# A change to a kernel

A Trainium2 kernel in raw Bass. Each change is traced through the code before it is run; then its result is given, and at the end why.

## The inputs

From the reference program:

~~~python
kernel_name = 'mk_adaln_d1_jaxref_r8_9651f8'
~~~

The reference program's inputs, by name, type and shape:

~~~text
L0_attn_x: float32 [16, 256, 128]
L0_attn_Wq: float32 [128, 128]
L0_attn_bq: float32 [128]
L0_attn_Wk: float32 [128, 128]
L0_attn_bk: float32 [128]
L0_attn_Wv: float32 [128, 128]
L0_attn_bv: float32 [128]
L0_attn_Wo: float32 [128, 128]
L0_attn_bo: float32 [128]
L0_attn_W1: float32 [128, 512]
L0_attn_b1: float32 [512]
L0_attn_W2: float32 [512, 128]
L0_attn_b2: float32 [128]
L0_attn_g1: float32 [128]
L0_attn_beta1: float32 [128]
L0_attn_g2: float32 [128]
L0_attn_beta2: float32 [128]
L0_ffn_W_r: float32 [128, 128]
L0_ffn_W_k: float32 [128, 128]
L0_ffn_W_v: float32 [128, 128]
L0_ffn_mu_r: float32 [128]
L0_ffn_mu_k: float32 [128]
L0_c: float32 [16, 128]
L0_wmod: float32 [128, 768]
~~~

## The kernel

This version passes the check below. Parts that the changes do not touch are left out, as marked.

~~~python
from contextlib import ExitStack
import numpy as np
import concourse.bass as bass
from concourse import mybir
F32 = mybir.dt.float32
BF16 = mybir.dt.bfloat16
ALU = mybir.AluOpType
ACT = mybir.ActivationFunctionType
S, L, D = 16, 256, 128
NC = L // 128
H, DH = 16, 8
FF = 4
# ... lines 13 to 22 stand in the diff
            return ctx.enter_context(nc.sbuf_tensor(name, shape, dt))
        def sem(name):
            return ctx.enter_context(nc.semaphore(name))
        banks = [ctx.enter_context(nc.psum_tensor(f"bank{i}", [128, 512], F32)) for i in range(8)]
        kqvo = sb("kqvo", [128, 4, D])
        wk, wq, wv, wo = (kqvo[:, i, :] for i in range(4))
        w12 = sb("w12", [128, 2, FF * 128])
        w1, w2 = w12[:, 0, :], w12[:, 1, :].rearrange("p (f d) -> p f d", f=FF)
        mix_w = sb("mix_w", [128, 3, D])
        wrT, wkT, wvT = (mix_w[:, i, :] for i in range(3))
        cols = sb("cols", [128, COLS])
        wmod = sb("wmod", [128, 6 * D])
        ident = sb("ident", [128, 128])
        ones = sb("ones", [128, 1])
        headmask = sb("headmask", [128, H, DH])
        power = sb("power", [128, NC])
# ... lines 39 to 41 left out
        b1_cols = sb("b1_cols", [128, FF])
        beta1_b2 = sb("beta1_b2", [128, 1])
# ... lines 44 to 48 left out
        modT = sb("modT", [128, KINDS, S])
# ... lines 50 to 58 left out
        high = [sb(f"high{i}", [3, D], BF16) for i in range(2)]
# ... lines 60 to 67 stand in the diff
        k_sb = sb("k_sb", [128, NC, D])
# ... lines 69 to 74 left out
        ksum = a_sb[:, D:D + 1]
        kv_raw = sb("kv_raw", [128, D])
# ... lines 77 to 81 left out
        ny = sb("ny", [128, NC, D])
        x1T = sb("x1T", [128, L])
        hid = sb("hid", [128, FF, L])
        z1 = sb("z1", [128, NC, D])
        xb = sb("xb", [128, NC, D])
        x2 = [sb(f"x2_{p}", [128, NC, D]) for p in range(2)]
        n3 = sb("n3", [128, NC, D])
        keepT = sb("keepT", [128, 2, L])
        mixT = sb("mixT", [128, 2, L])
# ... lines 91 to 99 stand in the diff
        vare = {n: sb(f"vare_{n}", [128, NC]) for n in NORMS}
        rstd = {n: sb(f"rstd_{n}", [128, NC]) for n in NORMS}
        x_in = [sem(f"x_in{i}") for i in range(3)]
        cols_loaded, kq_loaded = sem("cols_loaded"), sem("kq_loaded")
# ... lines 104 to 112 stand in the diff
        cols_mm, bv_mm, bias_mm, b1_mm = map(sem, ("cols_mm", "bv_mm", "bias_mm", "b1_mm"))
        bq_ok, b1_ok = sem("bq_ok"), sem("b1_ok")
        parts, cols_ok, bv_ok = sem("parts"), sem("cols_ok"), sem("bv_ok")
        gate_ok, shift_cols = sem("gate_ok"), sem("shift_cols")
# ... lines 117 to 119 left out
        (hT_ok, x1T_ok, expk_ok, expq_ok, attT_ok, hida_ok, hidb_ok, keep_ok, a_ok, tanh_ok, reluk_ok, ksq_ok) = map(
            sem, ("hT_ok x1T_ok expk_ok expq_ok attT_ok hida_ok hidb_ok keep_ok a_ok tanh_ok reluk_ok "
                 "ksq_ok").split())
        (n1_ok, ny_ok, n3_ok, k_ok, q_ok, wvm_ok, kvr_ok, den_ok, rden_ok, att_ok, z1_ok, x2_ok, mix_ok,
         prod_ok) = map(sem, ("n1_ok ny_ok n3_ok k_ok q_ok wvm_ok kvr_ok den_ok rden_ok att_ok z1_ok x2_ok mix_ok "
# ... lines 125 to 131 stand in the diff
        x_dram = a["x"].rearrange("s (c p) d -> p (s c) d", p=128)
        out_dram = out.rearrange("s (c p) d -> s p c d", p=128)
# ... lines 134 to 145 stand in the diff
            count = min(count, most)
            if count > 0:
                eng.wait_ge(signal, count)
        block = ctx.enter_context(nc.Block())
        @block.sync
        def _(sp):
            sp.dma_start(x_all[:, 0:NC, :], x_dram[:, 0:NC, :]).then_inc(x_in[0], 16)
            sp.dma_start(wmod[:, 0:2 * D], a["wmod"][:, 0:2 * D]).then_inc(wmod_loaded[0], 16)
            sp.dma_start(kqvo[:, 0:2, :], a["kqvo"][:, 0:2, :]).then_inc(kq_loaded, 16)
            sp.dma_start(kqvo[:, 2:4, :], a["kqvo"][:, 2:4, :]).then_inc(wvo_loaded, 16)
            sp.dma_start(x_all[:, NC:4 * NC, :], x_dram[:, NC:4 * NC, :]).then_inc(x_in[1], 16)
            sp.dma_start(wmod[:, 2 * D:], a["wmod"][:, 2 * D:]).then_inc(wmod_loaded[1], 16)
# ... lines 158 to 199 stand in the diff
            act.wait_ge(const_dve, 2)
            nc.scalar.activation(table_load[:, :], neg1[:, :], ACT.Tanh)
            act.dma_start(bias3[:, :], a["bk"].rearrange("(a d) -> a d", a=1).broadcast_to([3, D])).then_inc(bias_loaded, 16)
            act.wait_ge(cols_loaded, 16)
            nc.scalar.activation(tanh_c[:, :], cols[:, 0:S], ACT.Tanh, scale=0.5).then_inc(tanh_c_ok, 1)
            act.dma_start(mix_w[:, :, :], a["mix_w"]).then_inc(mix_loaded, 16)
# ... lines 206 to 211 stand in the diff
                    need(act, y_mm, sa - 1)
                    need(act, hT_mm, sa + 1)
                    nc.scalar.activation(hT[t % 2][:, :], banks[0][:, 0:L], ACT.Identity, scale=mod_col(CA, sa),
                                         bias=mod_col(SABO, sa)).then_inc(hT_ok, 1)
                if live(t - 2):
                    need(act, x1T_mm, sd + 1)
                    nc.scalar.activation(x1T[:, :], banks[7][:, 0:L], ACT.Identity, scale=cols[:, G1:G1 + 1],
                                         bias=beta1_b2[:, :]).then_inc(x1T_ok, 1)
                if live(t - 4):
                    need(act, mix_ok, sc)
# ... lines 222 to 232 stand in the diff
                    if t == 0:
# ... lines 234 to 260 left out
                if live(t - 4):
# ... lines 262 to 267 left out
                    nc.scalar.activation(tanh_r[:, :, :], chunked(banks[4]), ACT.Tanh, scale=0.5).then_inc(tanh_ok, 1)
                if t == 1:
                    act.wait_ge(gates_turned, 1)
# ... lines 271 to 278 stand in the diff
            nc.gpsimd.memset(headmask[:, :, :], 1.0).then_inc(const_pool, 1)
# ... lines 280 to 289 left out
            def norm_scale(name, count):
                need(pool, mv_ok[name], count)
                nc.gpsimd.tensor_tensor(vare[name][:, :], mv[name][:, :, 1], eps[:, :], ALU.add).then_inc(vare_ok[name], 1)
# ... lines 293 to 308 stand in the diff
                    nc.gpsimd.tensor_tensor(k_pair[:, :], k_sb[:, 0, :], k_sb[:, 1, :], ALU.add).then_inc(pair_ok, 1)
                y_first = t == S
                if y_first:
                    norm_scale("ny", sb_ + 1)
                if live(t - 3):
                    norm_scale("n3", sp_ + 1)
                if live(t):
                    need(pool, a_ok, sa + 1)
                    nc.gpsimd.tensor_tensor(kvs[:, D:D + H], headmask[:, :, 0], ksum.broadcast_to([128, H]),
                                            ALU.mult).then_inc(s16_ok, 1)
                if live(t - 1) and not y_first:
                    norm_scale("ny", sb_ + 1)
                if live(t):
                    need(pool, kvr_ok, sa + 1)
                    nc.gpsimd.tensor_tensor(kvs[:, 0:D], kv_raw[:, :], headmask[:, :, :].rearrange("p h d -> p (h d)"),
# ... lines 324 to 341 stand in the diff
            nc.vector.memset(ones[:, :], 1.0).then_inc(const_dve, 1)
            nc.vector.memset(neg1[:, :], -1.0).then_inc(const_dve, 1)
            nc.vector.memset(ones3[:, :], 0.0).then_inc(const_dve, 1)
            nc.vector.memset(eps[:, :], EPS_LN).then_inc(const_dve, 1)
# ... lines 346 to 349 left out
            def norm_stats(name, source):
                for c in range(NC):
                    ins = nc.vector.bn_stats(stats[name][:, c, :], source(c))
                ins.then_inc(stats_ok[name], 1)
            def norm_mv(name, count=None):
                if count is not None:
                    dve.wait_ge(const_dve, 1)
                    need(dve, stats_ok[name], count)
                for c in range(NC):
                    ins = nc.vector.bn_aggr(mv[name][:, c, :], stats[name][:, c, :])
                ins.then_inc(mv_ok[name], 1)
# ... lines 361 to 419 left out
            def shift_columns():
                dve.wait_ge(cols_ok, 2)
                for i in range(2):
                    mu = cols[:, MU + i:MU + i + 1]
                    nc.vector.tensor_scalar(modT[:, FIRST + i, :], modT[:, SB, :], mu, None, ALU.mult)
                    last = nc.vector.tensor_scalar(modT[:, MOVE + i, :], modT[:, CB, :], mu, None, ALU.mult)
                last.then_inc(shift_cols, 1)
                dve.wait_ge(shift_cols, 1)
                nc.vector.tensor_tensor(modT[:, KEEP:KEEP + 2, :], modT[:, CB:CB + 1, :].broadcast_to([128, 2, S]),
                                        modT[:, MOVE:MOVE + 2, :], ALU.subtract).then_inc(shift_cols, 1)
            def take_n3(t):
# ... lines 431 to 463 stand in the diff
                y = chunked(banks[1])
                z = chunked(banks[6])
                x2_p = x2[(t - 3) % 2]
                step_end(t - 1)
                def q_elu():
# ... lines 469 to 478 stand in the diff
                        last = nc.vector.tensor_tensor(att[:, c, :].rearrange("p (h d) -> p h d", h=H),
                                                       u[:, c, 0:D].rearrange("p (h d) -> p h d", h=H),
                                                       rden[:, c, :].unsqueeze(2).broadcast_to([128, H, DH]), ALU.mult)
                    last.then_inc(att_ok, 1)
# ... lines 483 to 499 left out
                if live(t - 1):
                    need(dve, den_ok, sb_ + 1)
# ... lines 502 to 516 stand in the diff
                    need(dve, expk_ok, sa + 1)
# ... lines 518 to 530 stand in the diff
                    norm_stats("n3", lambda c: x2_p[:, c, :])
                    if y_first:
                        norm_mv("ny", sb_ + 1)
                if t == 1:
# ... lines 535 to 548 stand in the diff
                    next_n1()
# ... lines 550 to 553 left out
                if live(t - 1) and not y_first:
                    norm_mv("ny", sb_ + 1)
                if t == 1:
# ... lines 557 to 569 stand in the diff
                if t == 1:
                    dve.wait_ge(b1_mm, 1)
# ... lines 572 to 578 stand in the diff
            def keep_warm(count):
                for _ in range(count):
                    nc.tensor.matmul(banks[7][:, 0:128], warm[:, :], warm[:, :], start=True, stop=True)
# ... lines 582 to 613 left out
            def transpose_in(bank, tile, signal):
                for c in range(NC):
                    last = nc.tensor.transpose(bank[:, c * 128:(c + 1) * 128], tile[:, c, :], ident[:, :])
                last.then_inc(signal, 1)
# ... lines 618 to 620 left out
            def feed_forward_out(f0, f1):
                for f in range(f0, f1):
                    for c in range(NC):
                        last = nc.tensor.matmul(banks[6][:, c * D:(c + 1) * D], hid[:, f, c * 128:(c + 1) * 128], w2[:, f, :],
                                                start=False, stop=(f == FF - 1 and c == NC - 1))
                return last
            def n3_transposes(t):
                sc = t - 4
                need(pe, n3_ok, sc + 1)
                need(pe, mix_ok, sc)
                transpose_in(banks[2], n3, h2T_mm)
            def mix_products(t):
                sc = t - 4
                if live(t - 4):
                    if sc == 0:
                        pe.wait_ge(mix_loaded, 16)
                    need(pe, attT_ok, sc + 4)
                    need(pe, mixk_ok, sc + 1)
                    nc.tensor.matmul(banks[0][:, 0:L], wkT, mixT[:, 1, :], start=True, stop=True).then_inc(kk_mm, 1)
                    need(pe, mix_ok, sc + 1)
                    need(pe, k_ok, sc + 5)
                    for c in range(NC):
                        last = nc.tensor.matmul(banks[4][:, c * D:(c + 1) * D], mixT[:, 0, c * 128:(c + 1) * 128], wrT,
                                                start=True, stop=True)
                    last.then_inc(r_mm, 1)
            def step(t):
# ... lines 647 to 667 left out
                if live(t - 2):
                    need(pe, ny_ok, sd + 1)
                    need(pe, hida_ok, sd)
                    transpose_in(banks[7], ny, x1T_mm)
# ... lines 672 to 683 stand in the diff
                    need(pe, q_ok, sb_ + 1)
                    need(pe, ny_ok, sb_)
                    for c in range(NC):
                        last = nc.tensor.matmul(banks[1][:, c * (D + H):(c + 1) * (D + H)], qT[:, c * 128:(c + 1) * 128],
# ... lines 688 to 736 left out
                if live(t):
                    need(pe, pair_ok, sa + 1)
                    nc.tensor.matmul(banks[3][:, D:D + 1], k_pair[:, :], ones[:, :], start=True, stop=True).then_inc(aks_mm, 1)
                    if t == 0:
                        keep_warm(2)
                if t == 1:
# ... lines 743 to 749 stand in the diff
                        need(pe, hida_ok, sd + 1)
# ... lines 751 to 754 left out
                if live(t):
                    need(pe, a_ok, sa + 1)
                    need(pe, wvm_ok, sa + 1)
# ... lines 758 to 781 stand in the diff
    nc = bacc.Bacc("TRN2", target_bir_lowering=False, num_devices=1)
    attn = {n: inputs[f"L0_attn_{n}"] for n in ("x", "Wq", "bq", "Wk", "bk", "Wv", "bv", "Wo", "bo", "W1", "b1", "W2", "b2",
# ... lines 784 to 804 left out
    scratch = {"bv": nc.dram_tensor("bv_rows_dram", (S, D), F32, kind="Internal").ap(),
               "rows": nc.dram_tensor("mod_rows_dram", (S, 3, D), F32, kind="Internal").ap()}
# ... lines 807 to 809 left out
~~~

## The check

Each version is built for the chip and then run in the instruction-level simulator with its race detector on. The run must end, and the outputs must be finite and agree with the reference within bounds. A version can fail by a data race, a semaphore race, a deadlock, NaN or inf, wrong values, a read of memory that it has not written, or a refusal by the build. The simulator fills memory that was never written with NaN and refuses most reads of bytes that still belong to an earlier tile.

## Change 1, to the kernel above

~~~diff
--- before.py
+++ after.py
@@ -13,10 +13,14 @@
 EPS_ATTN = 1e-6
 EPS_LN = 1e-5
 WARM = 8
-STEPS_DEEP = 4
+MIX_AT = 8
 G1, BETA1, MU, B1, BQ, B2, G2, BETA2, BO, COLS = (S + i for i in (0, 1, 2, 4, 8, 9, 10, 11, 12, 15))
 CA, CB, SA, SB, MOVE, KEEP, FIRST, SABO, KINDS = 0, 1, 2, 3, 4, 6, 8, 10, 11
 G_ROW, GB_ROW, GATE_ROW = range(3)
+R_W, K_W = range(2)
+BV_PARTS = ((0, 2), (2, 8), (8, 16))
+GM_PARTS = ((0, 2), (2, 6), (6, 11), (11, 16))
+LAST = S - 1
 def build(nc, a, out, scratch):
     with ExitStack() as ctx:
         def sb(name, shape, dt=F32):
@@ -60,8 +64,8 @@
         rest = sb("rest", [3, D])
         bias_parts = sb("bias_parts", [128, D], BF16)
         x_all = sb("x_all", [128, S * NC, D])
-        bv_row = [sb(f"bv_row{p}", [128, D]) for p in range(2)]
-        gm_rows = [sb(f"gm_rows{p}", [128, 3, D]) for p in range(2)]
+        bv_row = sb("bv_row", [128, S, D])
+        gm_rows = sb("gm_rows", [128, S, 3, D])
         n1 = [sb(f"n1_{p}", [128, NC, D]) for p in range(2)]
         hT = [sb(f"hT{p}", [128, L]) for p in range(2)]
         exp_k = sb("exp_k", [128, NC, D])
@@ -91,9 +95,16 @@
         tanh_r = sb("tanh_r", [128, NC, D])
         relu_k = sb("relu_k", [128, L])
         ksqT = sb("ksqT", [128, L])
-        wv_gate = sb("wv_gate", [128, D])
+        wv_gate = [sb(f"wv_gate{p}", [128, D]) for p in range(4)]
         prod = sb("prod", [128, NC, D])
-        out_sb = sb("out_sb", [128, NC, D])
+        out_sb = [sb(f"out_sb{p}", [128, NC, D]) for p in range(2)]
+        xb_last = sb("xb_last", [128, NC, D])
+        mix_now = sb("mix_now", [128, 2, D])
+        mix_prev = sb("mix_prev", [128, 2, D])
+        h2 = [sb(f"h2_{p}", [128, 1 + L]) for p in range(2)]
+        shift_n3 = sb("shift_n3", [128, NC])
+        relu_last, ksq_last = sb("relu_last", [128, L]), sb("ksq_last", [128, L])
+        tanh_last, prod_last, out_last = (sb(n, [128, NC, D]) for n in ("tanh_last", "prod_last", "out_last"))
         NORMS = ("n1", "ny", "z", "n3")
         stats = {n: sb(f"stats_{n}", [128, NC, 6]) for n in NORMS}
         mv = {n: sb(f"mv_{n}", [128, NC, 2]) for n in NORMS}
@@ -104,9 +115,10 @@
         wmod_loaded = [sem(f"wmod_loaded{i}") for i in range(2)]
         wvo_loaded, w12_loaded, mix_loaded = map(sem, ("wvo_loaded", "w12_loaded", "mix_loaded"))
         bv_loaded, bias_loaded, bv_stored, rows_stored = map(sem, ("bv_loaded", "bias_loaded", "bv_stored", "rows_stored"))
-        bv_in = [sem(f"bv_in{p}") for p in range(2)]
-        gm_in = [sem(f"gm_in{p}") for p in range(2)]
-        stored = sem("stored")
+        bv_in = [sem(f"bv_in{i}") for i in range(len(BV_PARTS))]
+        gm_in = [sem(f"gm_in{i}") for i in range(len(GM_PARTS))]
+        stored = [sem(f"stored{p}") for p in range(2)]
+        stored_last = [sem(f"stored_last{c}") for c in range(NC)]
         const_pool, const_dve = sem("const_pool"), sem("const_dve")
         tanh_c_ok, silu_ok = sem("tanh_c_ok"), sem("silu_ok")
         warm_ok, gates_turned, rows_ok = sem("warm_ok"), sem("gates_turned"), sem("rows_ok")
@@ -125,7 +137,12 @@
                               "prod_ok").split())
         stats_ok = {n: sem(f"stats_ok_{n}") for n in NORMS}
         mv_ok = {n: sem(f"mv_ok_{n}") for n in NORMS}
-        mixk_ok, last_ok = sem("mixk_ok"), sem("last_ok")
+        mixk_ok, keepk_ok = sem("mixk_ok"), sem("keepk_ok")
+        hid_last, vare_last, shift_ok, mixw_ok = map(sem, ("hid_last", "vare_last", "shift_ok", "mixw_ok"))
+        x2_last, n3_last, z_last, h2T_last, kk_last, r_last, v_last, h2_ok, relu_last_ok, ksq_last_ok, tanh_last_ok, \
+            prod_last_ok, out_last_ok = ([sem(f"{n}{c}") for c in range(NC)] for n in (
+                "x2_last n3_last z_last h2T_last kk_last r_last v_last h2_ok relu_last_ok ksq_last_ok tanh_last_ok "
+                "prod_last_ok out_last_ok").split())
         s16_ok, kv_ok, xb_ok, wvg_ok, out_ok, pair_ok = map(sem, "s16_ok kv_ok xb_ok wvg_ok out_ok pair_ok".split())
         vare_ok = {n: sem(f"vare_ok_{n}") for n in NORMS}
         rstd_ok = {n: sem(f"rstd_ok_{n}") for n in NORMS}
@@ -134,12 +151,16 @@
         def chunked(bank):
             return bank[:, 0:NC * D].rearrange("p (c d) -> p c d", c=NC)
         def steps(step):
-            for t in range(S + STEPS_DEEP):
+            for t in range(S + 1):
                 step(t)
         def live(s):
             return 0 <= s < S
         def draining(t):
             return t >= S
+        def part_of(parts, s):
+            return next(i for i, (first, end) in enumerate(parts) if first <= s < end)
+        def gate_tile(s):
+            return wv_gate[s % 4]
         def hidden_bank(t):
             return banks[3] if draining(t) else banks[6]
         def need(eng, signal, count, most=S):
@@ -158,42 +179,34 @@
             sp.wait_ge(bv_ok, 1)
             sp.dma_start(scratch["bv"], bv_rows[:, :]).then_inc(bv_stored, 16)
             sp.wait_ge(bv_stored, 16)
-            def load_bv(t):
-                if not live(t):
-                    return
-                s, p = t, t % 2
-                need(sp, kvr_ok, s - 1)
-                sp.dma_start(bv_row[p][:, :], scratch["bv"][s:s + 1, :].broadcast_to([128, D])).then_inc(bv_in[p], 16)
-            def load_gm(t):
-                if not live(t):
-                    return
-                s, p = t, t % 2
-                need(sp, wvg_ok, s - 1)
-                sp.dma_start(gm_rows[p][:, :, :],
-                             scratch["rows"][s:s + 1, :, :].broadcast_to([128, 3, D])).then_inc(gm_in[p], 16)
-            def store(t):
-                if not live(t):
-                    return
-                s = t
-                need(sp, out_ok, s + 1)
-                if s == S - 1:
-                    sp.dma_start(out_dram[s, :, 0, :], out_sb[:, 0, :]).then_inc(stored, 16)
-                else:
-                    sp.dma_start(out_dram[s:s + 1, :, :, :].squeeze(0), out_sb[:, :, :]).then_inc(stored, 16)
+            def load_bv(i):
+                first, end = BV_PARTS[i]
+                sp.dma_start(bv_row[:, first:end, :],
+                             scratch["bv"][first:end, :].unsqueeze(0).broadcast_to([128, end - first, D])).then_inc(bv_in[i], 16)
+            def load_gm(i):
+                first, end = GM_PARTS[i]
+                sp.dma_start(gm_rows[:, first:end, :, :],
+                             scratch["rows"][first:end, :, :].unsqueeze(0).broadcast_to([128, end - first, 3, D])).then_inc(
+                                 gm_in[i], 16)
             load_bv(0)
+            sp.dma_start(w12[:, :, :], a["w12"]).then_inc(w12_loaded, 16)
             load_bv(1)
-            sp.dma_start(w12[:, :, :], a["w12"]).then_inc(w12_loaded, 16)
             sp.dma_start(x_all[:, 4 * NC:, :], x_dram[:, 4 * NC:, :]).then_inc(x_in[2], 16)
+            load_bv(2)
             sp.wait_ge(rows_ok, 1)
             sp.dma_start(scratch["rows"], mod_rows[:, :, :]).then_inc(rows_stored, 16)
             sp.wait_ge(rows_stored, 16)
-            def step(t):
-                if t > 0:
-                    load_bv(t + 1)
-                load_gm(t - 2)
-                store(t - 4)
-            steps(step)
-            sp.wait_ge(stored, 16 * (S + 1))
+            for i in range(len(GM_PARTS)):
+                load_gm(i)
+            for s in range(LAST):
+                sp.wait_ge(out_ok, s + 1)
+                sp.dma_start(out_dram[s, :, :, :], out_sb[s % 2][:, :, :]).then_inc(stored[s % 2], 16)
+            sp.wait_ge(out_last_ok[0], 1)
+            sp.dma_start(out_dram[LAST, :, 0, :], out_last[:, 0, :]).then_inc(stored_last[0], 16)
+            sp.wait_ge(stored[0], 16 * (S // 2))
+            sp.wait_ge(stored[1], 16 * (S // 2 - 1))
+            for c in range(NC):
+                sp.wait_ge(stored_last[c], 16)
         @block.scalar
         def _(act):
             act.dma_start(cols[:, :], a["cols"]).then_inc(cols_loaded, 16)
@@ -206,6 +219,11 @@
             act.wait_ge(cols_ok, 1)
             def mod_col(kind, s):
                 return modT[:, kind, s:s + 1]
+            def keep_first(s):
+                nc.scalar.activation(keepT[:, :, 0:1], modT[:, FIRST:FIRST + 2, s:s + 1], ACT.Copy)
+            def keep(i, s):
+                nc.scalar.activation(keepT[:, i, 1:L], banks[2][:, 0:L - 1], ACT.Identity, scale=mod_col(KEEP + i, s),
+                                     bias=mod_col(SB, s)).then_inc((keep_ok, keepk_ok)[i], 1)
             def step(t):
                 sa, sb_, sd, sc = t, t - 1, t - 2, t - 4
                 if live(t):
@@ -222,11 +240,9 @@
                     need(act, h2T_mm, sc + 1)
                     if sc == 0:
                         act.wait_ge(shift_cols, 2)
-                    nc.scalar.activation(keepT[:, :, 0:1], modT[:, FIRST:FIRST + 2, sc:sc + 1], ACT.Copy)
-                    for i in range(2):
-                        last = nc.scalar.activation(keepT[:, i, 1:L], banks[2][:, 0:L - 1], ACT.Identity,
-                                                    scale=mod_col(KEEP + i, sc), bias=mod_col(SB, sc))
-                    last.then_inc(keep_ok, 1)
+                    keep_first(sc)
+                    keep(K_W, sc)
+                    keep(R_W, sc)
                 if live(t):
                     need(act, k_mm, sa + 1)
                     nc.scalar.activation(exp_k[:, :, :], chunked(banks[4]), ACT.Exp, bias=neg1[:, :]).then_inc(expk_ok, 1)
@@ -271,8 +287,65 @@
                     nc.scalar.activation(mod_rows[:, :, :], banks[2][0:S, D:4 * D].rearrange("p (k d) -> p k d", k=3),
                                          ACT.Copy).then_inc(rows_ok, 1)
             steps(step)
-            act.wait_ge(last_ok, 2)
-            act.dma_start(out_dram[S - 1, :, 1, :], out_sb[:, 1, :]).then_inc(stored, 16)
+            def squared_relu(bank, relu, square, part, relu_signal, signal, count):
+                nc.scalar.activation(relu[:, part], bank[:, part], ACT.Relu).then_inc(relu_signal, 1)
+                act.wait_ge(relu_signal, count)
+                nc.scalar.activation(square[:, part], relu[:, part], ACT.Square).then_inc(signal, 1)
+            s13, s14 = LAST - 2, LAST - 1
+            whole, c0, c1 = slice(0, L), slice(0, 128), slice(128, L)
+            act.wait_ge(mix_ok, s13)
+            keep_first(s13)
+            act.wait_ge(x1T_mm, S)
+            nc.scalar.activation(x1T[:, :], banks[7][:, 0:L], ACT.Identity, scale=cols[:, G1:G1 + 1],
+                                 bias=beta1_b2[:, :]).then_inc(x1T_ok, 1)
+            act.wait_ge(h2T_mm, s13 + 1)
+            keep(K_W, s13)
+            act.wait_ge(w1a_mm, S)
+            for f in range(FF):
+                if f == 2:
+                    act.wait_ge(w1b_mm, S)
+                bank = banks[3] if f >= 2 else banks[7]
+                nc.scalar.activation(hid[:, f, :], bank[:, f % 2 * L:(f % 2 + 1) * L], ACT.Relu,
+                                     bias=b1_cols[:, f:f + 1]).then_inc(hid_last, 1)
+            keep(R_W, s13)
+            act.wait_ge(shift_ok, 1)
+            for c in range(NC):
+                last = nc.scalar.activation(n3[:, c, :], x2[s14 % 2][:, c, :], ACT.Identity, scale=rstd["n3"][:, c:c + 1],
+                                            bias=shift_n3[:, c:c + 1])
+            last.then_inc(n3_ok, 1)
+            act.wait_ge(kk_mm, s13 + 1)
+            squared_relu(banks[0], relu_k, ksqT, whole, reluk_ok, ksq_ok, s13 + 1)
+            act.wait_ge(h2T_mm, s14 + 1)
+            nc.scalar.activation(h2[0][:, 1:1 + L], banks[2][:, 0:L], ACT.Identity, scale=mod_col(CB, s14),
+                                 bias=mod_col(SB, s14)).then_inc(h2_ok[0], 1)
+            act.wait_ge(r_mm, s13 + 1)
+            act.wait_ge(prod_ok, s13)
+            nc.scalar.activation(tanh_r[:, :, :], chunked(banks[4]), ACT.Tanh, scale=0.5).then_inc(tanh_ok, 1)
+            def h2_of_last(c):
+                act.wait_ge(h2T_last[c], 1)
+                nc.scalar.activation(h2[1][:, 1 + c * 128:1 + (c + 1) * 128], banks[(7, 3)[c]][:, 0:128], ACT.Identity,
+                                     scale=mod_col(CB, LAST), bias=mod_col(SB, LAST)).then_inc(h2_ok[1], 1)
+            def squared_relu_of_last(c):
+                act.wait_ge(kk_last[c], 1)
+                squared_relu(banks[(0, 2)[c]], relu_last, ksq_last, (c0, c1)[c], relu_last_ok[c], ksq_last_ok[c], 1)
+            def tanh_of_last(c):
+                act.wait_ge(r_last[c], 1)
+                nc.scalar.activation(tanh_last[:, c, :], banks[(4, 1)[c]][:, c * D:(c + 1) * D], ACT.Tanh,
+                                     scale=0.5).then_inc(tanh_last_ok[c], 1)
+            h2_of_last(0)
+            act.wait_ge(kk_mm, s14 + 1)
+            act.wait_ge(v_mm, s13 + 1)
+            squared_relu(banks[0], relu_k, ksqT, whole, reluk_ok, ksq_ok, s14 + 1)
+            h2_of_last(1)
+            act.wait_ge(r_mm, s14 + 1)
+            act.wait_ge(prod_ok, s14)
+            nc.scalar.activation(tanh_r[:, :, :], chunked(banks[4]), ACT.Tanh, scale=0.5).then_inc(tanh_ok, 1)
+            squared_relu_of_last(0)
+            tanh_of_last(0)
+            squared_relu_of_last(1)
+            tanh_of_last(1)
+            act.wait_ge(out_last_ok[1], 1)
+            act.dma_start(out_dram[LAST, :, 1, :], out_last[:, 1, :]).then_inc(stored_last[1], 16)
         @block.gpsimd
         def _(pool):
             nc.gpsimd.memset(ident[:, :], 0.0).then_inc(const_pool, 1)
@@ -293,16 +366,31 @@
                 need(pool, vare_ok[name], count)
                 nc.gpsimd.tensor_tensor(rstd[name][:, :], vare[name][:, :], power[:, :], ALU.pow).then_inc(rstd_ok[name], 1)
             norm_scale("n1", 1)
+            def gate_weights(s):
+                need(pool, v_mm, s - 3)
+                pool.wait_ge(gm_in[part_of(GM_PARTS, s)], 16)
+                nc.gpsimd.tensor_tensor(gate_tile(s)[:, :], wvT, gm_rows[:, s, GATE_ROW, :], ALU.mult).then_inc(wvg_ok, 1)
+            def x_plus_shift(s, tile):
+                pool.wait_ge(gm_in[part_of(GM_PARTS, s)], 16)
+                nc.gpsimd.tensor_tensor(tile[:, :, :], x_all[:, NC * s:NC * (s + 1), :],
+                                        gm_rows[:, s, GB_ROW:GB_ROW + 1, :].broadcast_to([128, NC, D]),
+                                        ALU.add).then_inc(xb_ok, 1)
+            def take_out(s):
+                need(pool, stored[s % 2], 16 * (s // 2))
+                need(pool, prod_ok, s + 1)
+                nc.gpsimd.tensor_tensor(out_sb[s % 2][:, :, :], x2[s % 2][:, :, :], prod[:, :, :], ALU.add).then_inc(out_ok, 1)
             def step(t):
                 sa, sb_, sd, sp_, sc = t, t - 1, t - 2, t - 3, t - 4
                 if live(t + 1):
                     norm_scale("n1", sa + 2)
                 if live(t - 4):
-                    need(pool, v_mm, sc)
                     if sc == 0:
                         pool.wait_ge(mix_loaded, 16)
-                    nc.gpsimd.tensor_tensor(wv_gate[:, :], wvT, gm_rows[t % 2][:, GATE_ROW, :],
-                                            ALU.mult).then_inc(wvg_ok, 1)
+                    gate_weights(sc)
+                if t == S:
+                    x_plus_shift(LAST, xb_last)
+                    for s in range(LAST - 2, S):
+                        gate_weights(s)
                 if live(t):
                     need(pool, aks_mm, sa)
                     need(pool, k_ok, sa + 1)
@@ -324,18 +412,35 @@
                                             ALU.mult).then_inc(kv_ok, 1)
                 if live(t - 2):
                     need(pool, x2_ok, sd)
-                    need(pool, gm_in[t % 2], 16 * (sd // 2 + 1), 16 * S)
-                    nc.gpsimd.tensor_tensor(xb[:, :, :], x_all[:, NC * sd:NC * (sd + 1), :],
-                                            gm_rows[t % 2][:, GB_ROW:GB_ROW + 1, :].broadcast_to([128, NC, D]),
-                                            ALU.add).then_inc(xb_ok, 1)
-                    norm_scale("z", sd + 1)
+                    x_plus_shift(sd, xb)
+                    if t < S:
+                        norm_scale("z", sd + 1)
+                    else:
+                        tail_scale("z", slice(0, NC), 1)
                 if live(t - 4):
-                    need(pool, stored, 16 * sc, 16 * S)
-                    need(pool, prod_ok, sc + 1)
-                    part = slice(0, 1) if sc == S - 1 else slice(0, NC)
-                    nc.gpsimd.tensor_tensor(out_sb[:, part, :], x2[t % 2][:, part, :], prod[:, part, :],
-                                            ALU.add).then_inc(out_ok, 1)
+                    take_out(sc)
+                if t == MIX_AT:
+                    nc.gpsimd.tensor_tensor(mix_now[:, :, :], mix_w[:, 0:2, :],
+                                            cols[:, MU:MU + 2].unsqueeze(2).broadcast_to([128, 2, D]),
+                                            ALU.mult).then_inc(mixw_ok, 1)
+                    pool.wait_ge(mixw_ok, 1)
+                    nc.gpsimd.tensor_tensor(mix_prev[:, :, :], mix_w[:, 0:2, :], mix_now[:, :, :],
+                                            ALU.subtract).then_inc(mixw_ok, 1)
+                    for i in range(2):
+                        nc.gpsimd.memset(h2[i][:, 0:1], 0.0).then_inc(mixw_ok, 1)
+            def tail_scale(name, part, count):
+                pool.wait_ge(vare_last, count)
+                nc.gpsimd.tensor_tensor(rstd[name][:, part], vare[name][:, part], power[:, part],
+                                        ALU.pow).then_inc(rstd_ok[name], 1)
             steps(step)
+            first, second = slice(0, 1), slice(1, 2)
+            tail_scale("n3", slice(0, NC), 2)
+            tail_scale("z", first, 3)
+            tail_scale("z", second, 4)
+            tail_scale("n3", first, 5)
+            tail_scale("n3", second, 6)
+            take_out(LAST - 2)
+            take_out(LAST - 1)
         @block.vector
         def _(dve):
             nc.vector.memset(warm[:, :], 1.0).then_inc(warm_ok, 1)
@@ -431,33 +536,43 @@
                 sp_ = t - 3
                 need(dve, h2T_mm, sp_)
                 normalise("n3", n3, lambda c: x2[(t - 3) % 2][:, c, :], sp_ + 1, n3_ok)
+            def centred(s):
+                z = chunked(banks[6])
+                need(dve, mv_ok["z"], s + 1)
+                dve.wait_ge(gm_in[part_of(GM_PARTS, s)], 16)
+                for c in range(NC):
+                    last = nc.vector.scalar_tensor_tensor(z1[:, c, :], z[:, c, :], mv["z"][:, c, 0:1],
+                                                          gm_rows[:, s, G_ROW, :], ALU.subtract, ALU.mult)
+                last.then_inc(z1_ok, 1)
+            def middle(s):
+                need(dve, xb_ok, s + 1)
+                need(dve, out_ok, s - 1)
+                need(dve, z1_ok, s + 1)
+                need(dve, rstd_ok["z"], s + 1)
+                for c in range(NC):
+                    last = nc.vector.scalar_tensor_tensor(x2[s % 2][:, c, :], z1[:, c, :], rstd["z"][:, c:c + 1],
+                                                          xb[:, c, :], ALU.mult, ALU.add)
+                last.then_inc(x2_ok, 1)
             def step_end(t):
                 sd, sc = t - 2, t - 4
                 z = chunked(banks[6])
                 if live(t - 2):
                     need(dve, z_mm, sd + 1)
                     norm_stats("z", lambda c: z[:, c, :])
-                z_first = t == S + 1
-                if z_first:
+                if live(t - 4):
+                    gated(sc)
+                if live(t - 2):
                     norm_mv("z", sd + 1)
-                    take_n3(t)
-                if live(t - 4):
-                    need(dve, tanh_ok, sc + 1)
-                    need(dve, v_mm, sc + 1)
-                    if sc == S - 1:
-                        dve.wait_ge(out_ok, S - 1)
-                        dve.wait_ge(stored, 16 * (S - 1))
-                        for c, signal in enumerate((prod_ok, last_ok)):
-                            nc.vector.scalar_tensor_tensor(prod[:, c, :], tanh_r[:, c, :], 1.0, banks[5][:, c * D:(c + 1) * D],
-                                                           ALU.add, ALU.mult).then_inc(signal, 1)
-                        dve.wait_ge(last_ok, 1)
-                        nc.vector.tensor_tensor(out_sb[:, 1, :], x2[(S - 1) % 2][:, 1, :], prod[:, 1, :],
-                                                ALU.add).then_inc(last_ok, 1)
-                    else:
-                        nc.vector.scalar_tensor_tensor(prod[:, :, :], tanh_r[:, :, :], 1.0, chunked(banks[5]), ALU.add,
-                                                       ALU.mult).then_inc(prod_ok, 1)
-                if live(t - 2) and not z_first:
-                    norm_mv("z", sd + 1)
+            def gated(s):
+                need(dve, tanh_ok, s + 1)
+                need(dve, v_mm, s + 1)
+                need(dve, out_ok, s)
+                nc.vector.scalar_tensor_tensor(prod[:, :, :], tanh_r[:, :, :], 1.0, chunked(banks[5]), ALU.add,
+                                               ALU.mult).then_inc(prod_ok, 1)
+            def mix_half(i, s):
+                need(dve, (keep_ok, keepk_ok)[i], s + 1)
+                nc.vector.scalar_tensor_tensor(mixT[:, i, :], banks[2][:, 0:L], modT[:, MOVE + i, s:s + 1],
+                                               keepT[:, i, :], ALU.mult, ALU.add).then_inc((mix_ok, mixk_ok)[i], 1)
             def step(t):
                 sa, sb_, sd, sp_, sc = t, t - 1, t - 2, t - 3, t - 4
                 u = banks[1][:, 0:NC * (D + H)].rearrange("p (c e) -> p c e", c=NC)
@@ -469,10 +584,6 @@
                     need(dve, expq_ok, sa + 1)
                     nc.vector.scalar_tensor_tensor(qT[:, :], exp_q[:, :], 1.0, relu_q[:, :], ALU.min,
                                                    ALU.add).then_inc(q_ok, 1)
-                def mix(i):
-                    need(dve, keep_ok, sc + 1)
-                    nc.vector.scalar_tensor_tensor(mixT[:, i, :], banks[2][:, 0:L], modT[:, MOVE + i, sc:sc + 1],
-                                                   keepT[:, i, :], ALU.mult, ALU.add).then_inc((mix_ok, mixk_ok)[i], 1)
                 def attention():
                     need(dve, rden_ok, sb_ + 1)
                     for c in range(NC):
@@ -502,15 +613,11 @@
                     nc.vector.reciprocal(rden[:, :, :], den[:, :, :]).then_inc(rden_ok, 1)
                 if t == S:
                     attention()
-                if draining(t) and t != S + 2:
-                    mix(1)
-                    mix(0)
+                if draining(t):
+                    mix_half(K_W, sc)
+                    mix_half(R_W, sc)
                 if live(t - 3):
-                    need(dve, rstd_ok["z"], sp_ + 1)
-                    for c in range(NC):
-                        last = nc.vector.scalar_tensor_tensor(z1[:, c, :], z[:, c, :], mv["z"][:, c, 0:1],
-                                                              gm_rows[(t - 3) % 2][:, G_ROW, :], ALU.subtract, ALU.mult)
-                    last.then_inc(z1_ok, 1)
+                    centred(sp_)
                 if live(t - 1) and not draining(t):
                     attention()
                 if live(t):
@@ -518,13 +625,7 @@
                     nc.vector.scalar_tensor_tensor(k_sb[:, :, :], exp_k[:, :, :], 1.0, chunked(banks[4]), ALU.min,
                                                    ALU.max).then_inc(k_ok, 1)
                 if live(t - 3):
-                    need(dve, xb_ok, sp_ + 1)
-                    need(dve, out_ok, sp_ - 1)
-                    need(dve, z1_ok, sp_ + 1)
-                    for c in range(NC):
-                        last = nc.vector.scalar_tensor_tensor(x2_p[:, c, :], z1[:, c, :], rstd["z"][:, c:c + 1],
-                                                              xb[:, c, :], ALU.mult, ALU.add)
-                    last.then_inc(x2_ok, 1)
+                    middle(sp_)
                     if y_first:
                         y_stats()
                     need(dve, x2_ok, sp_ + 1)
@@ -535,14 +636,10 @@
                     second_columns()
                     gate_columns()
                 if live(t - 4) and not draining(t):
-                    mix(1)
-                    mix(0)
-                if t == S + 2:
-                    mix(1)
+                    mix_half(K_W, sc)
+                    mix_half(R_W, sc)
                 if live(t - 3):
                     norm_mv("n3", sp_ + 1)
-                if t == S + 2:
-                    mix(0)
                 if t < 3:
                     q_elu()
                 if live(t + 1) and not (t == 1):
@@ -557,13 +654,15 @@
                     next_n1()
                 if y_first:
                     normalise("ny", ny, lambda c: y[:, c, :], sb_ + 1, ny_ok)
-                if live(t - 3) and not (t == S + 1):
+                if t == S:
+                    gated(sc)
+                if live(t - 3):
                     take_n3(t)
                 if live(t):
                     need(dve, a_ok, sa + 1)
-                    need(dve, bv_in[t % 2], 16 * (sa // 2 + 1), 16 * S)
+                    need(dve, bv_in[part_of(BV_PARTS, sa)], 16, 16)
                     need(dve, kv_mm, sa + 1)
-                    nc.vector.scalar_tensor_tensor(kv_raw[:, :], bv_row[t % 2][:, :], ksum, banks[3][:, 0:D],
+                    nc.vector.scalar_tensor_tensor(kv_raw[:, :], bv_row[:, sa, :], ksum, banks[3][:, 0:D],
                                                    ALU.mult, ALU.add).then_inc(kvr_ok, 1)
                 if live(t - 1) and not y_first:
                     normalise("ny", ny, lambda c: y[:, c, :], sb_ + 1, ny_ok)
@@ -572,7 +671,85 @@
                     nc.vector.tensor_tensor(b1_cols[:, :], cols[:, B1:B1 + FF], banks[6][:, 0:FF], ALU.subtract).then_inc(b1_ok, 1)
                     shift_columns()
             steps(step)
-            step_end(S + STEPS_DEEP - 1)
+            s13, s14 = LAST - 2, LAST - 1
+            def stats_of(name, source, c):
+                nc.vector.bn_stats(stats[name][:, c, :], source).then_inc(stats_ok[name], 1)
+            def mv_of(name, c, count):
+                dve.wait_ge(stats_ok[name], count)
+                nc.vector.bn_aggr(mv[name][:, c, :], stats[name][:, c, :]).then_inc(mv_ok[name], 1)
+            def vare_of(name, part, count):
+                dve.wait_ge(mv_ok[name], count)
+                nc.vector.tensor_scalar(vare[name][:, part], mv[name][:, part, 1], EPS_LN, None, ALU.add).then_inc(vare_last, 1)
+            def z_of_last(c):
+                return banks[(6, 1)[c]][:, c * D:(c + 1) * D]
+            def z_norm_of_last(c):
+                dve.wait_ge(z_last[c], 1)
+                stats_of("z", z_of_last(c), c)
+                mv_of("z", c, S + c)
+                vare_of("z", slice(c, c + 1), S + c)
+            def centred_last(c):
+                nc.vector.scalar_tensor_tensor(z1[:, c, :], z_of_last(c), mv["z"][:, c, 0:1], gm_rows[:, LAST, G_ROW, :],
+                                               ALU.subtract, ALU.mult).then_inc(z1_ok, 1)
+            def middle_last(c):
+                dve.wait_ge(xb_ok, S)
+                dve.wait_ge(out_ok, s13)
+                dve.wait_ge(z1_ok, S + c)
+                dve.wait_ge(rstd_ok["z"], S + c)
+                nc.vector.scalar_tensor_tensor(x2[LAST % 2][:, c, :], z1[:, c, :], rstd["z"][:, c:c + 1], xb_last[:, c, :],
+                                               ALU.mult, ALU.add).then_inc(x2_last[c], 1)
+            def n3_norm_of_last(c):
+                dve.wait_ge(x2_last[c], 1)
+                stats_of("n3", x2[LAST % 2][:, c, :], c)
+                mv_of("n3", c, S + c)
+                vare_of("n3", slice(c, c + 1), S + c)
+            def n3_of_last(c):
+                dve.wait_ge(h2T_mm, S - 1)
+                dve.wait_ge(rstd_ok["n3"], S + c)
+                nc.vector.tensor_scalar(n3[:, c, :], x2[LAST % 2][:, c, :], mv["n3"][:, c, 0:1], rstd["n3"][:, c:c + 1],
+                                        ALU.subtract, ALU.mult).then_inc(n3_last[c], 1)
+            def gated_last(c):
+                dve.wait_ge(tanh_last_ok[c], 1)
+                dve.wait_ge(v_last[c], 1)
+                nc.vector.scalar_tensor_tensor(prod_last[:, c, :], tanh_last[:, c, :], 1.0,
+                                               banks[(5, 6)[c]][:, c * D:(c + 1) * D], ALU.add,
+                                               ALU.mult).then_inc(prod_last_ok[c], 1)
+            def out_of_last(c):
+                dve.wait_ge(prod_last_ok[c], 1)
+                nc.vector.tensor_tensor(out_last[:, c, :], x2[LAST % 2][:, c, :], prod_last[:, c, :],
+                                        ALU.add).then_inc(out_last_ok[c], 1)
+            z = chunked(banks[6])
+            dve.wait_ge(z_mm, LAST)
+            norm_stats("z", lambda c: z[:, c, :])
+            norm_mv("z", LAST)
+            vare_of("z", slice(0, NC), LAST)
+            centred(s14)
+            mix_half(K_W, s13)
+            middle(s14)
+            dve.wait_ge(x2_ok, LAST)
+            norm_stats("n3", lambda c: x2[s14 % 2][:, c, :])
+            norm_mv("n3", LAST)
+            vare_of("n3", slice(0, NC), LAST)
+            z_norm_of_last(0)
+            mix_half(R_W, s13)
+            dve.wait_ge(rstd_ok["n3"], LAST)
+            nc.vector.scalar_tensor_tensor(shift_n3[:, :], mv["n3"][:, :, 0], -1.0, rstd["n3"][:, :], ALU.mult,
+                                           ALU.mult).then_inc(shift_ok, 1)
+            centred_last(0)
+            z_norm_of_last(1)
+            middle_last(0)
+            dve.wait_ge(n3_ok, LAST)
+            n3_norm_of_last(0)
+            centred_last(1)
+            middle_last(1)
+            n3_norm_of_last(1)
+            n3_of_last(0)
+            gated(s13)
+            n3_of_last(1)
+            gated(s14)
+            gated_last(0)
+            out_of_last(0)
+            gated_last(1)
+            out_of_last(1)
         @block.tensor
         def _(pe):
             pe.wait_ge(warm_ok, 1)
@@ -672,12 +849,7 @@
                 if live(t - 4):
                     if sc == 0:
                         pe.wait_ge(rows_ok, 1)
-                    if t == S + 2:
-                        keep_warm(2)
-                    if not (t == S + 3):
-                        n3_transposes(t)
-                    if t >= S + 2:
-                        keep_warm(5)
+                    n3_transposes(t)
                 if live(t - 1):
                     need(pe, s16_ok, sb_ + 1)
                     need(pe, kv_ok, sb_ + 1)
@@ -743,7 +915,6 @@
                     hidden_bias()
                     turn_gates()
                 mix_products(t)
-                z_first = t == S + 1
                 if live(t - 2):
                     if draining(t):
                         need(pe, z1_ok, sd)
@@ -758,24 +929,108 @@
                     nc.tensor.matmul(banks[3][:, 0:D], a_sb[:, 0:D], wv_mod[:, :], start=True, stop=True).then_inc(kv_mm, 1)
                 if live(t - 2):
                     feed_forward_out(0, 2)
-                if z_first:
-                    need(pe, hidb_ok, sd + 1)
-                    feed_forward_out(2, FF).then_inc(z_mm, 1)
-                if t == S + 2:
-                    n3_transposes(t + 1)
                 if live(t - 4):
                     need(pe, ksq_ok, sc + 1)
                     need(pe, wvg_ok, sc + 1)
                     need(pe, q_ok, sc + 5)
+                    need(pe, prod_ok, sc)
                     for c in range(NC):
-                        last = nc.tensor.matmul(banks[5][:, c * D:(c + 1) * D], ksqT[:, c * 128:(c + 1) * 128], wv_gate[:, :],
+                        last = nc.tensor.matmul(banks[5][:, c * D:(c + 1) * D], ksqT[:, c * 128:(c + 1) * 128], gate_tile(sc)[:, :],
                                                 start=True, stop=True)
                     last.then_inc(v_mm, 1)
-                if live(t - 2) and not z_first:
+                if live(t - 2):
                     if draining(t):
                         need(pe, hidb_ok, sd + 1)
                     feed_forward_out(2, FF).then_inc(z_mm, 1)
             steps(step)
+            s13, s14 = LAST - 2, LAST - 1
+            def tokens(c):
+                return slice(c * 128, (c + 1) * 128)
+            pe.wait_ge(ny_ok, S)
+            pe.wait_ge(hida_ok, LAST)
+            transpose_in(banks[7], ny, x1T_mm)
+            n3_transposes(s13 + 4)
+            pe.wait_ge(x1T_ok, S)
+            pe.wait_ge(hidb_ok, LAST)
+            for f in range(FF):
+                bank = banks[3] if f >= 2 else banks[7]
+                last = nc.tensor.matmul(bank[:, f % 2 * L:(f % 2 + 1) * L], w1[:, f * 128:(f + 1) * 128], x1T[:, :],
+                                        start=True, stop=True)
+                if f % 2 == 1:
+                    last.then_inc((w1a_mm, w1b_mm)[f // 2], 1)
+            pe.wait_ge(z1_ok, LAST)
+            for c in range(NC):
+                dest = banks[(6, 1)[c]][:, c * D:(c + 1) * D]
+                nc.tensor.matmul(dest, x1T[:, tokens(c)], ident[:, :], start=True, stop=False, is_transpose=True)
+                for f in range(FF):
+                    if c == 0:
+                        pe.wait_ge(hid_last, f + 1)
+                    last = nc.tensor.matmul(dest, hid[:, f, tokens(c)], w2[:, f, :], start=False, stop=(f == FF - 1))
+                last.then_inc(z_last[c], 1)
+            def value_product(s):
+                pe.wait_ge(ksq_ok, s + 1)
+                pe.wait_ge(wvg_ok, s + 1)
+                pe.wait_ge(prod_ok, s)
+                for c in range(NC):
+                    last = nc.tensor.matmul(banks[5][:, c * D:(c + 1) * D], ksqT[:, tokens(c)], gate_tile(s)[:, :],
+                                            start=True, stop=True)
+                last.then_inc(v_mm, 1)
+            def key_product(bank, tile, first, count):
+                nc.tensor.matmul(bank[:, first:first + count], mix_now[:, K_W, :], tile[:, 1 + first:1 + first + count],
+                                 start=True, stop=False)
+                return nc.tensor.matmul(bank[:, first:first + count], mix_prev[:, K_W, :], tile[:, first:first + count],
+                                        start=False, stop=True)
+            def receptance_product(bank, tile, c):
+                nc.tensor.matmul(bank[:, c * D:(c + 1) * D], tile[:, 1 + c * 128:1 + (c + 1) * 128], mix_now[:, R_W, :],
+                                 start=True, stop=False)
+                return nc.tensor.matmul(bank[:, c * D:(c + 1) * D], tile[:, tokens(c)], mix_prev[:, R_W, :], start=False,
+                                        stop=True)
+            def transpose_last(c):
+                pe.wait_ge(n3_last[c], 1)
+                pe.wait_ge(hid_last, FF)
+                nc.tensor.transpose(banks[(7, 3)[c]][:, 0:128], n3[:, c, :], ident[:, :]).then_inc(h2T_last[c], 1)
+            def key_last(c):
+                pe.wait_ge(h2_ok[1], c + 1)
+                if c == 0:
+                    pe.wait_ge(reluk_ok, LAST)
+                else:
+                    pe.wait_ge(h2_ok[0], 1)
+                key_product(banks[(0, 2)[c]], h2[1], c * 128, 128).then_inc(kk_last[c], 1)
+            def receptance_last(c):
+                if c == 0:
+                    pe.wait_ge(tanh_ok, LAST)
+                else:
+                    pe.wait_ge(z1_ok, S + 1)
+                receptance_product(banks[(4, 1)[c]], h2[1], c).then_inc(r_last[c], 1)
+            def value_last(c):
+                pe.wait_ge(ksq_last_ok[c], 1)
+                pe.wait_ge(wvg_ok, S)
+                if c == 0:
+                    pe.wait_ge(prod_ok, LAST)
+                nc.tensor.matmul(banks[(5, 6)[c]][:, c * D:(c + 1) * D], ksq_last[:, tokens(c)], gate_tile(LAST)[:, :],
+                                 start=True, stop=True).then_inc(v_last[c], 1)
+            mix_products(s13 + 4)
+            pe.wait_ge(n3_ok, LAST)
+            pe.wait_ge(mix_ok, s13 + 1)
+            transpose_in(banks[2], n3, h2T_mm)
+            value_product(s13)
+            pe.wait_ge(h2_ok[0], 1)
+            pe.wait_ge(mixw_ok, 4)
+            pe.wait_ge(reluk_ok, s13 + 1)
+            key_product(banks[0], h2[0], 0, L).then_inc(kk_mm, 1)
+            transpose_last(0)
+            pe.wait_ge(tanh_ok, s13 + 1)
+            for c in range(NC):
+                last = receptance_product(banks[4], h2[0], c)
+            last.then_inc(r_mm, 1)
+            transpose_last(1)
+            key_last(0)
+            value_product(s14)
+            key_last(1)
+            receptance_last(0)
+            value_last(0)
+            receptance_last(1)
+            value_last(1)
 def kernel(**inputs):
     import concourse.bacc as bacc
     from concourse.bass_utils import run_bass_kernel_spmd
~~~

### Trace

1. The diff, hunk by hunk.
   - Constants: `STEPS_DEEP` gives way to `MIX_AT`, part tables and `LAST = 15`.
   - Buffers: `bv_row` and `gm_rows` become resident for all samples. `wv_gate` gets 4 tiles and `out_sb` 2. New: `xb_last`, `mix_now`, `mix_prev`, `h2`, `shift_n3` and the `*_last` tiles.
   - Semaphores: per-part loads, two `stored`, `keepk_ok`, `vare_last`, per-chunk `*_last` lists.
   - `steps` now runs t = 0..16.
   - SP: part loads, then a store loop and final waits.
   - ACT: `keep` split per half; a hand-written tail for samples 13, 14, 15.
   - Pool: `gate_weights`, `x_plus_shift`, `take_out`, `tail_scale`, and a tail.
   - DVE: `centred`, `middle`, `gated`, `mix_half`, and a tail.
   - PE: `gate_tile`, a new `prod_ok` wait before banks[5], and a tail using banks 0 to 7.

2. Space. `gm_rows` takes 16·3·128·4 = 24 KiB per partition, `bv_row` 8 KiB, `x_all` 16 KiB. The other new tiles are 0.5 to 1 KiB each. The full total cannot be formed from the printed lines, but the growth is roughly 45 KiB against about 208 KiB.

3. Loads. `load_gm` fills 0..2, 2..6, 6..11 and 11..16, each on its own semaphore, and every reader waits `gm_in[part_of(GM_PARTS, s)]` at 16. `bv_row` is read after `bv_in[part_of(BV_PARTS, sa)]`. Both are written once, so nothing overwrites them.

4. Loop end, t = 16. Samples still moving are 15 (attention), 14 (feed forward), 13 (`centred`, `middle`) and 12 (mixing). DVE runs `step_end(15)`: z statistics for 13 and `gated(11)`, which needs `out_ok` 11 from Pool's step 14. Later `gated(12)` needs `v_mm` 13 from PE's step 16 and `out_ok` 12 from Pool's step 15. Neither closes a cycle.

5. Does `xb_ok` mislead? At t = 16 `x_plus_shift(LAST, xb_last)` raises it from 14 to 15, and `xb` for sample 14 raises it to 16. `middle(14)` waits only for 15. It also needs `rstd_ok["z"]` at 15, which `tail_scale("z", slice(0, NC), 1)` raises after the `xb` add on Pool. Each Pool core takes its share in order and the increment needs all eight cores, so `xb` is complete by then.

6. Gate tiles. At t = 16 samples 12 to 15 use tiles 0, 1, 2, 3. `gate_weights(15)` waits `v_mm` 12, so sample 11 is done with tile 3.

7. Tail scale counts. DVE raises `vare_last` for z of 14, n3 of 14, z chunks 0 and 1 of 15, then n3 chunks 0 and 1. Pool waits for 1, 2, 3, 4, 5, 6 in that order. `rstd_ok["n3"]` stands at 14 after the loop, then reaches 15, 16, 17, matching `LAST` and `S + c`. `z1_ok` reaches 15, 16, 17, matching PE's `LAST` and `S + 1`.

8. PE banks in the tail. The z products of 15 go to banks 6 and 1; bank 6 waits `z1_ok` 15, bank 1 was read before `ny_ok` 16. Each chunk opens with `start=True` in its own bank. Chunk 1 of bank 4 starts only after chunk 0 of the same product has stopped, so the bit clearing the Trainium skill's PSUM page describes for `first_mm` harms no open sum. `key_last(0)` into bank 0 waits `reluk_ok` 15; `key_last(1)` into bank 2 waits `h2_ok[0]`, after the last read there.

9. Deadlock in the tail? DVE's `z_norm_of_last(0)` needs `z_last[0]`, then `z1_ok` 15 and `hid_last`; ACT computes `hid` after `keep(K_W, 13)`, which needs `h2T_mm` 14, issued by PE before the hidden products. `mix_half(R_W, 13)` follows `keep(R_W, 13)`, itself after `hid`. `n3` of 14 on ACT needs `shift_ok`, raised after that mix without needing ACT again. No cycle appears.

10. The x2 tiles. `x2 = [sb(f"x2_{p}", ...) for p in range(2)]` is unchanged, so there are two. `middle` writes `x2[s % 2]`; for 13 that is `x2[1]`, for 14 `x2[0]`. `middle(14)` needs `out_ok` 13, so `take_out(12)` has finished with `x2[0]`. `middle_last` writes `x2[LAST % 2]`, which is `x2[1]`, the tile of sample 13. Is sample 13 finished there by then?

11. `middle_last` waits `dve.wait_ge(out_ok, s13)`, with `s13 = 13`. `out_ok` 13 means samples 0 to 12 were taken; sample 13's take would be the fourteenth. The general rule in `middle` is `need(dve, out_ok, s - 1)`, giving 14 for sample 15. So this wait does not cover `take_out(13)`.

12. Could another line order the read first? Pool's `take_out(LAST - 2)` has `need(pool, prod_ok, 14)`, then adds `x2[1]` and `prod`. `prod_ok` 14 comes from `gated(s13)`. DVE's printed order is `middle_last(0)`, ..., `middle_last(1)`, `n3_norm_of_last(1)`, `n3_of_last(0)`, `gated(s13)`. Both chunks of `x2[1]` hold sample 15 before `gated(13)` is issued, and the DVE queue is strict FIFO by the Trainium skill's PSUM page. No copy of sample 13's `x2` is made elsewhere in the tail.

13. The kind of failure. The overwrite precedes `prod_ok` 14, and Pool's read follows it, so the pair is ordered and no race stands. `out_sb[1]` for sample 13 becomes x2 of sample 15 plus prod of sample 13: finite, and stored to `out_dram[13]`. The other tail outputs use the right tiles: 14 reads `x2[0]`, 15 reads `x2[1]`.

14. Weighing. The loads, counts and banks traced close. The reuse of `x2[1]` is wrong on every schedule, since one queue's order fixes it, and it blocks nothing. The forecast is a completed run whose sample 13 differs widely from the reference.

Verdict before the run: it gives wrong values (chance of passing: 4 in 100).

### Result

The version failed with a data race.

~~~text
RaceCondition: Single-core race (core 0)
WRITE(out_sb0) without proper synchronization with prior op READ(out_sb0) that updates stored0 to 32, but this WRITE only waited on stored0 >= 16. The prior op is SDMA packets on HWDGE queue of SP (qSPDynamicHW) engines 0,1,2,3,4,5,6,7,8,9,10,11,12,13,14,15 (#18 on engine 0).
Prior Instruction I-78 :  SP DMACopy wait:S[out_ok]>=3 out=[dt.float32@out_set+65536:[[128, 128], [16384, 2], [1, 128]]] in=[dt.float32@out_sb0_set:[[256, 128], [128, 2], [1, 128]]] queue=qSPDynamicHW mode=Copy oob_is_err=True cce_op=AluOpType.bypass single_packet=False ant_dge_precooked=True  update:S[stored0]+=16
Current Instruction I-944 :  PL TensorTensor wait:S[prod_ok]>=5 out=[dt.float32@out_sb0_set:[[256, 128], [1, 256]]] in=[dt.float32@x2_0_set:[[256, 128], [1, 256]], dt.float32@prod_set:[[256, 128], [1, 256]]] op=AluOpType.add  update:S[out_ok]++1
~~~

## Trying a fix

The prior store I-78 waits `out_ok` 3, so it is sample 2's read of `out_sb0` and raises `stored0` to 32. I-944 waits `prod_ok` 5, so it is `take_out(4)`, which overwrites that tile. Its count is 16 * (4 // 2) = 32, but `need` applies `min(count, most)` with `most=S`, 16. The new `need(pool, stored[s % 2], 16 * (s // 2))` dropped the old limit `16 * S`, so only sample 0's store is awaited. A repair can restore that limit; this serves every later sample and both tiles. Separately, steps 10 to 13 found `x2[LAST % 2]` overwriting sample 13 before `gated(s13)`. Waiting for `out_ok` 14 there would deadlock, since `gated(s13)` comes later on DVE, so sample 15 needs its own tile.

~~~diff
--- before.py
+++ after.py
@@ -89,5 +89,5 @@
         z1 = sb("z1", [128, NC, D])
         xb = sb("xb", [128, NC, D])
-        x2 = [sb(f"x2_{p}", [128, NC, D]) for p in range(2)]
+        x2 = [sb(f"x2_{p}", [128, NC, D]) for p in range(3)]
         n3 = sb("n3", [128, NC, D])
         keepT = sb("keepT", [128, 2, L])
@@ -377,5 +377,5 @@
                                         ALU.add).then_inc(xb_ok, 1)
             def take_out(s):
-                need(pool, stored[s % 2], 16 * (s // 2))
+                need(pool, stored[s % 2], 16 * (s // 2), 16 * S)
                 need(pool, prod_ok, s + 1)
                 nc.gpsimd.tensor_tensor(out_sb[s % 2][:, :, :], x2[s % 2][:, :, :], prod[:, :, :], ALU.add).then_inc(out_ok, 1)
@@ -696,9 +696,9 @@
                 dve.wait_ge(z1_ok, S + c)
                 dve.wait_ge(rstd_ok["z"], S + c)
-                nc.vector.scalar_tensor_tensor(x2[LAST % 2][:, c, :], z1[:, c, :], rstd["z"][:, c:c + 1], xb_last[:, c, :],
+                nc.vector.scalar_tensor_tensor(x2[2][:, c, :], z1[:, c, :], rstd["z"][:, c:c + 1], xb_last[:, c, :],
                                                ALU.mult, ALU.add).then_inc(x2_last[c], 1)
             def n3_norm_of_last(c):
                 dve.wait_ge(x2_last[c], 1)
-                stats_of("n3", x2[LAST % 2][:, c, :], c)
+                stats_of("n3", x2[2][:, c, :], c)
                 mv_of("n3", c, S + c)
                 vare_of("n3", slice(c, c + 1), S + c)
@@ -706,5 +706,5 @@
                 dve.wait_ge(h2T_mm, S - 1)
                 dve.wait_ge(rstd_ok["n3"], S + c)
-                nc.vector.tensor_scalar(n3[:, c, :], x2[LAST % 2][:, c, :], mv["n3"][:, c, 0:1], rstd["n3"][:, c:c + 1],
+                nc.vector.tensor_scalar(n3[:, c, :], x2[2][:, c, :], mv["n3"][:, c, 0:1], rstd["n3"][:, c:c + 1],
                                         ALU.subtract, ALU.mult).then_inc(n3_last[c], 1)
             def gated_last(c):
@@ -716,5 +716,5 @@
             def out_of_last(c):
                 dve.wait_ge(prod_last_ok[c], 1)
-                nc.vector.tensor_tensor(out_last[:, c, :], x2[LAST % 2][:, c, :], prod_last[:, c, :],
+                nc.vector.tensor_tensor(out_last[:, c, :], x2[2][:, c, :], prod_last[:, c, :],
                                         ALU.add).then_inc(out_last_ok[c], 1)
             z = chunked(banks[6])
~~~

`take_out(4)` now waits `stored0` 32, and sample 14 waits 112, which seven even-numbered stores supply; SP needs nothing later from Pool for them, so no cycle arises. The third `x2` tile adds 1 KiB per partition, and its four users all run on DVE, so sample 13 keeps `x2[1]` until `take_out(LAST - 2)`. The long tail was hidden behind the first race, and left-out lines could hold another fault; both weigh moderately against a pass. Chance of passing: 80 in 100.

The patched version failed with a data race.

~~~text
PsumBankConflict: PSUM bank conflict (core 0): DVE READ(bank2) and the earlier Activation READ(bank2) both use PSUM bank 2, partitions 0-31, and nothing orders them: the earlier instruction is Activation instruction #263 and engine DVE is only synchronized with Activation instructions through #262. Two engines may not access one 2048-byte PSUM bank within the same 32-partition quadrant at the same time, reads included and whether or not their bytes overlap (here partitions 0-127 on Activation and 0-127 on DVE): the bank is one single-ported RAM per partition and the hardware does not arbitrate. On trn2 the NEFF runs to completion and NRT reports TRAINIUM_NC_ERROR_TYPE_PSUM_COLLISION (NRT_EXEC_COMPLETED_WITH_ERR, code 1004), a colliding read can return corrupted data and a colliding Activation or DVE write is mostly dropped; measured for every pairing of a PE write, an Activation read or write and a DVE read or write in one block, clean across quadrants and across banks. Order the two with a semaphore wait, or put them on different banks. (neuron-cc's scheduler fences such pairs, in a
~~~

### A second try, on top of the first

The first try's race on `out_sb0` is gone, and a bank collision that it hid now shows. DVE is synchronized through Activation #262, but #263 also reads bank 2. This matches `keep(K_W, s)`, which raises `keepk_ok`, followed by `keep(R_W, s)`. The change made `mix_half(K_W, s)` wait for `keepk_ok` alone, where the old `mix` waited for both halves, so DVE reads bank 2 beside `keep(R_W, s)`. A repair can order these reads. In the loop DVE can await `keep_ok`; making ACT wait there could deadlock against DVE's `expk_ok` wait. The tail has the same slip for sample 13. There `keepk_ok` can stay the early signal if ACT waits for `mixk_ok` 14 before `keep(R_W, s13)`. The message is cut after its neuron-cc remark.

~~~diff
--- before.py
+++ after.py
@@ -308,4 +308,5 @@
                 nc.scalar.activation(hid[:, f, :], bank[:, f % 2 * L:(f % 2 + 1) * L], ACT.Relu,
                                      bias=b1_cols[:, f:f + 1]).then_inc(hid_last, 1)
+            act.wait_ge(mixk_ok, s13 + 1)
             keep(R_W, s13)
             act.wait_ge(shift_ok, 1)
@@ -571,5 +572,5 @@
                                                ALU.mult).then_inc(prod_ok, 1)
             def mix_half(i, s):
-                need(dve, (keep_ok, keepk_ok)[i], s + 1)
+                need(dve, keepk_ok if i == K_W and s == LAST - 2 else keep_ok, s + 1)
                 nc.vector.scalar_tensor_tensor(mixT[:, i, :], banks[2][:, 0:L], modT[:, MOVE + i, s:s + 1],
                                                keepT[:, i, :], ALU.mult, ALU.add).then_inc((mix_ok, mixk_ok)[i], 1)
~~~

Samples 0 to 12 regain the old `keep_ok` order. For sample 13, DVE's key mix needs `keepk_ok` 14, which ACT raises before its new wait; the preceding `centred(s14)` needs only loop work, so `mixk_ok` reaches 14 without a cycle. The other tail banks trace as ordered: ACT and DVE meet on a bank only across PE waits. No space is added. A remaining fault in the left-out lines is the main risk. Chance of passing: 84 in 100.

The patched version passed the check.

The run confirms that the build, races and values pass; the patched version was not run on a chip. The patch cures the faults. The second try puts the missing order too widely: for samples 0 to 11, DVE passes `need(dve, expk_ok, sa + 1)` before `mix_half(K_W, sc)`, and ACT raises that count after `keep(R_W, sc)`, so their reads of bank 2 were already ordered. Only sample 12, mixed at t = 16 where no such wait stands, and sample 13 in the tail lacked the order; for samples 0 to 11 the wait for `keep_ok` adds none. No run tested the `x2` hunk alone. "Needs only loop work" is inexact: `centred(s14)` also needs the tail's `norm_mv("z", LAST)`. `dve.wait_ge(out_ok, s13)` in `middle_last` now guards nothing and could go.

## Why change 1 failed

The printed `need` caps a count at `most`, which defaults to `S`, 16. Counts that step by one per sample fit under that; DMA counts that climb past 16 need the wider bound. Before the change, `need(pool, stored, 16 * sc, 16 * S)` gave it.

The skill's DMA page says that only the full completion count shows a DMA to be finished, so on a chip sample 2's store may send sample 4's bytes.

For the collision on bank 2, the skill's PSUM page gives the rule: two engines may not access one bank and quadrant at the same time, and a ScalarE read beside a VectorE read collides as well. Before the change, `last.then_inc(keep_ok, 1)` signalled only after both of ACT's reads.

The trace in hindsight. No step visited `take_out`'s `stored` wait. Step 1 merely listed `take_out`, and step 14 said that the loads, counts and banks traced close. Putting s = 4 through the printed `count = min(count, most)` would have shown the gap. Step 14's forecast of a completed run was therefore false. Step 3 is loose where it says that every reader waits for `gm_in`: `centred_last` has no such wait, and rests on the one in `centred(s14)` for the same part, earlier on DVE. Step 2 is also loose, without bearing on the failure: `shift_n3` is 8 bytes per partition, not 0.5 to 1 KiB, and net of the tiles replaced the growth is about 40.5 KiB.

Steps 10 to 13 hold by the code as a separate fault, sample 13's overwritten `x2[1]`. The run of change 1 stopped at a race, so its wrong values were never shown; both tries are free of it, since sample 15 uses `x2[2]`.

Steps 8 and 9 missed the collision that the second run reported. Step 8 checked PE's writes to bank 2, and step 9 placed `mix_half(R_W, 13)` after `keep(R_W, 13)`, but neither asked what ACT reads while DVE's `mix_half(K_W, s)` reads `banks[2]`.

To carry over. When a change rewrites a wait made through a helper that clips its count, put the first sample whose count exceeds the default bound through the helper, above all for DMA semaphores that climb by 16. When one completion signal is split in two, recheck which engine may now access the same PSUM bank and quadrant meanwhile, unless another wait already orders the two.
